# A change to a kernel

A Trainium2 kernel in Tile. Each change is traced through the code before it is run; then its result is given, and at the end why.

## The inputs

The reference program's inputs, by name, type and shape:

~~~text
x: float32 [1, 128, 256]
ctx_768: float32 [1, 12544, 192]
L0_xattn_Wq: float32 [256, 256]
L0_xattn_bq: float32 [256]
L0_xattn_Wk: float32 [192, 256]
L0_xattn_bk: float32 [256]
L0_xattn_Wv: float32 [192, 256]
L0_xattn_bv: float32 [256]
L0_xattn_W1: float32 [256, 512]
L0_xattn_b1: float32 [512]
L0_xattn_W2: float32 [512, 256]
L0_xattn_b2: float32 [256]
L0_attn_c_attn_w: float32 [256, 768]
L0_attn_c_attn_b: float32 [768]
L0_attn_c_proj_w: float32 [256, 256]
L0_attn_c_proj_b: float32 [256]
L0_ffn_Wg: float32 [256, 8]
L0_ffn_bg: float32 [8]
L0_ffn_W1: float32 [8, 256, 1024]
L0_ffn_b1: float32 [8, 1024]
L0_ffn_W2: float32 [8, 1024, 256]
L0_ffn_b2: float32 [8, 256]
L1_xattn_Wq: float32 [256, 1024]
L1_xattn_Wk: float32 [192, 1024]
L1_xattn_Wv: float32 [192, 1024]
L1_xattn_Wo: float32 [1024, 256]
L1_xattn_bo: float32 [256]
L1_attn_W: float32 [256, 256]
L1_ffn_router_kernel_DE: float32 [256, 8]
L1_ffn_kernel_gating_EDF: float32 [8, 256, 512]
L1_ffn_kernel_up_EDF: float32 [8, 256, 512]
L1_ffn_kernel_down_EFD: float32 [8, 512, 256]
~~~

## The kernel

This version passes the check below. Parts that the changes do not touch are left out, as marked.

~~~python
from contextlib import ExitStack, contextmanager
import concourse.bass as bass
import concourse.tile as tile
from concourse import mybir
from concourse.masks import make_identity
from concourse._compat import with_exitstack
F32 = mybir.dt.float32
AF = mybir.ActivationFunctionType
ALU = mybir.AluOpType
AX = mybir.AxisListType
P = 128
D = 256
C = 192
SK = 12544
NH = 16
NE = 8
KB = 512
SB = 1024
RING = 27
EPS = 1e-5
ROW_BV, ROW_XB2, ROW_AV, ROW_PROJ, ROW_BO, ROW_BG = 0, 256, 512, 768, 1024, 1280
ROWS = 1288
COL_BQ, COL_BK, COL_XB1, COL_AQK, COL_B1 = 0, 2, 4, 8, 12
COLS = 76
@with_exitstack
def perceiver(ctx: ExitStack, tc: tile.TileContext, a: dict, out: bass.AP):
    nc = tc.nc
    const = ctx.enter_context(tc.tile_pool(name="const", bufs=1))
    ring = ctx.enter_context(tc.tile_pool(name="ring", bufs=RING))
    xp = ctx.enter_context(tc.tile_pool(name="xp", bufs=2))
    small = ctx.enter_context(tc.tile_pool(name="small", bufs=4))
    banks = {}
    @contextmanager
    def psum_pool(name, w):
        with tc.tile_pool(name=name, bufs=2, space=bass.MemoryType.PSUM) as pool:
            banks["pool"], banks["w"] = pool, w
            yield pool
    def ps_s(name):
        return banks["pool"].tile([P, 2, KB], F32, tag="s", name=name)
    def ps_w(name):
        return banks["pool"].tile([P, KB], F32, tag="w", name=name, bufs=banks["w"])
    def slot(name):
        return ring.tile([P, 2 * KB], F32, tag="p", name=name)
    def slot_weight(name, ap):
        k, n = ap.shape
        t = slot(name)[:, : (k // P) * n].rearrange("p (c n) -> p c n", n=n)
        nc.sync.dma_start(t, ap.rearrange("(c p) n -> p c n", p=P))
        return t
    ps_wide, ps_t, ps_mm = ps_s, ps_w, ps_w
    x = xp.tile([P, D], F32, tag="x", name="x0")
    nc.sync.dma_start(x, a["x"][0])
    def weight(pool, name, ap, tag=None):
        k, n = ap.shape
        t = pool.tile([P, k // P, n], F32, tag=tag or name, name=name)
        nc.sync.dma_start(t, ap.rearrange("(c p) n -> p c n", p=P))
        return t
    def context_weight(pool, name, ap):
        n = ap.shape[1]
        lo = pool.tile([P, n], F32, tag=name + "_lo", name=name + "_lo")
        hi = pool.tile([P, n], F32, tag=name + "_hi", name=name + "_hi")
        nc.sync.dma_start(lo, ap[0:P, :])
        nc.sync.dma_start(hi[0:64, :], ap[P:C, :])
        nc.sync.dma_start(hi[64:P, :], ap[P:C, :])
        return lo, hi
    ident = const.tile([P, P], F32, name="ident")
    make_identity(nc, ident)
    ones = const.tile([P, P], F32, name="ones")
    nc.gpsimd.memset(ones, 1.0)
    headmask = const.tile([P, 8], F32, name="headmask")
# ... lines 70 to 78 left out
    parity = const.tile([P, 2], F32, name="parity")
    for u in range(2):
        nc.vector.tensor_reduce(
            parity[:, u : u + 1], headmask.rearrange("p (i u) -> p u i", u=2)[:, u, :], AX.X, ALU.add
        )
    causal = const.tile([P, P], F32, name="causal")
# ... lines 85 to 89 left out
    rank = const.tile([P, NE], F32, name="rank")
    for e in range(NE):
        nc.gpsimd.memset(rank[:, e : e + 1], float(NE - e))
    eps = const.tile([P, 1], F32, name="eps")
    nc.gpsimd.memset(eps, EPS)
    rows = const.tile([1, ROWS], F32, name="rows")
    cols = const.tile([P, COLS], F32, name="cols")
    nc.sync.dma_start(cols, a["cols"])
    nc.sync.dma_start(rows, a["rows"])
    def add_row(ps, off, n, start=False, rows=rows):
        nc.tensor.matmul(ps, ones[0:1, :], rows[0:1, off : off + n], start=start, stop=True)
    def layernorm(x, name):
        stats = small.tile([P, nc.vector.BN_STATS_DIM], F32, tag="bnst", name=name + "_st")
        nc.vector.bn_stats(stats, x)
        mv = small.tile([P, nc.vector.BN_AGGR_DIM], F32, tag="bnmv", name=name + "_mv")
        nc.vector.bn_aggr(mv, stats)
        std = small.tile([P, 1], F32, tag="std", name=name + "_std")
        nc.scalar.activation(std, mv[:, 1:2], AF.Sqrt, bias=eps)
        rstd = small.tile([P, 1], F32, tag="rstd", name=name + "_rstd")
        nc.vector.reciprocal(rstd, std)
        xn = xp.tile([P, D], F32, tag="xn", name=name)
        nc.vector.tensor_scalar(xn, x, mv[:, 0:1], rstd, ALU.subtract, ALU.mult)
        return xn, transposed(xp, xn, 2, name + "T", tag="xnT")
    def transposed(pool, t, n, name, tag):
        tT = pool.tile([P, n, P], F32, tag=tag, name=name)
        for g in range(0, n, 4):
            m = min(4, n - g)
            pt = ps_t(f"{name}_ps{g}")
            for i in range(m):
                nc.tensor.transpose(pt[:, i * P : (i + 1) * P], t[:, (g + i) * P : (g + i + 1) * P], ident)
            nc.vector.tensor_copy(tT[:, g : g + m, :].rearrange("p c n -> p (c n)"), pt[:, : m * P])
        return tT
    def residual(x, ps, name):
        y = xp.tile([P, D], F32, tag="x", name=name)
        nc.vector.tensor_tensor(y, ps, x, ALU.add)
        return y
    def block_diagonal(pool, qT, chunk, qbd):
        nc.vector.tensor_tensor(
            qbd[:, 8 * chunk : 8 * chunk + 8, :],
            qT.unsqueeze(1).to_broadcast([P, 8, P]),
            headmask.unsqueeze(2).to_broadcast([P, 8, P]),
            ALU.mult,
        )
    def normalised(pool, acc, hd, name):
        rden = small.tile([P, NH], F32, tag="rden", name=name + "_rden")
        nc.vector.reciprocal(rden, acc[:, :, hd])
        o = pool.tile([P, NH, hd], F32, tag="o", name=name)
        nc.vector.tensor_tensor(
            o, acc[:, :, 0:hd], rden.unsqueeze(2).to_broadcast([P, NH, hd]), ALU.mult
        )
        return o.rearrange("p h d -> p (h d)")
    NS = (SK + SB - 1) // SB
    def load_context(pool, name, s, bufs):
        k0 = s * SB
        n = min(SB, SK - k0)
        h = n // 2
        lo = pool.tile([P, SB], F32, tag="ctx_lo", name=name + "_lo", bufs=bufs)
        hi = pool.tile([P, SB // 2], F32, tag="ctx_hi", name=name + "_hi", bufs=bufs)
        nc.sync.dma_start(lo[:, :n], a["ctxT"][0:P, k0 : k0 + n])
        for r in range(2):
            nc.sync.dma_start(
                hi[64 * r : 64 * r + 64, :h], a["ctxT"][P:C, k0 + r * h : k0 + (r + 1) * h]
            )
        return lo, hi, h
    def project_keys(name, wk, cx, j):
        lo, hi, h = cx
        ps = [ps_w(f"{name}_{r}") for r in range(2)]
        js = slice(j * P, (j + 1) * P)
        def tiled():
            for r in range(2):
                rs = slice(64 * r, 64 * r + 64)
                nc.tensor.matmul(ps[r][:, :h], wk[1][rs, js], hi[rs, :h], start=True, stop=False)
        def whole(r):
            nc.tensor.matmul(ps[r][:, :h], wk[0][:, js], lo[:, r * h : (r + 1) * h], start=False, stop=True)
        return ps, tiled, whole
    def project_values(name, wv, cx, j):
        lo, hi, h = cx
        ps = [ps_w(f"{name}_{r}") for r in range(2)]
        js = slice(j * P, (j + 1) * P)
        def tiled():
            for kc in range(h // P):
                ks = slice(kc * P, (kc + 1) * P)
                for r in range(2):
                    rs = slice(64 * r, 64 * r + 64)
                    nc.tensor.matmul(
                        ps[r][:, ks], hi[rs, ks], wv[1][rs, js], start=(kc == 0), stop=False,
                        skip_group_check=True,
                    )
        def whole(r):
            for kc in range(h // P):
                nc.tensor.matmul(
                    ps[r][:, kc * P : (kc + 1) * P], lo[:, r * h + kc * P : r * h + (kc + 1) * P],
                    wv[0][:, js], start=False, stop=True, skip_group_check=True,
                )
        return ps, tiled, whole
    def turned(pt, src):
        m = src.shape[1]
        for i in range(m):
            nc.tensor.transpose(pt[:, i * P : (i + 1) * P], src[:, i, :], ident)
        return pt[:, : m * P].rearrange("p (m q) -> p m q", q=P)
    def spread_column(dst, col):
        nc.tensor.transpose(dst, col.to_broadcast([P, P]), ident)
    def evacuated(i, dst, src):
        if i:
            nc.scalar.copy(dst, src)
        else:
            nc.vector.tensor_copy(dst, src)
    def router(logits, name):
        nmax = small.tile([P, 1], F32, tag="r_nmax", name=name + "_nmax")
        nc.vector.tensor_reduce(nmax, logits, AX.X, ALU.max, negate=True)
        pr = small.tile([P, NE], F32, tag="r_e", name=name + "_e")
        nc.scalar.activation(pr, logits, AF.Exp, bias=nmax)
        tot = small.tile([P, 1], F32, tag="r_tot", name=name + "_tot")
        nc.vector.tensor_reduce(tot, pr, AX.X, ALU.add)
        rtot = small.tile([P, 1], F32, tag="r_rtot", name=name + "_rtot")
        nc.vector.reciprocal(rtot, tot)
        prob = small.tile([P, NE], F32, tag="r_p", name=name + "_p")
        nc.vector.tensor_scalar(prob, pr, rtot, None, ALU.mult)
        best = []
        for i in range(2):
            m = small.tile([P, 1], F32, tag=f"r_m{i}", name=f"{name}_m{i}")
            nc.vector.tensor_reduce(m, prob, AX.X, ALU.max)
            at = small.tile([P, NE], F32, tag=f"r_at{i}", name=f"{name}_at{i}")
            nc.vector.scalar_tensor_tensor(at, prob, m, rank, ALU.is_equal, ALU.mult)
            first = small.tile([P, 1], F32, tag=f"r_first{i}", name=f"{name}_first{i}")
            nc.vector.tensor_reduce(first, at, AX.X, ALU.max)
            oh = small.tile([P, NE], F32, tag=f"r_oh{i}", name=f"{name}_oh{i}")
            nc.vector.tensor_scalar(oh, at, first, None, ALU.is_equal)
            best.append((m, oh))
            if i == 0:
                rest = small.tile([P, NE], F32, tag="r_rest", name=name + "_rest")
# ... lines 221 to 223 left out
    def combined(best, ws, scale, name):
        w = small.tile([P, NE], F32, tag="r_w", name=name + "_w")
        nc.vector.tensor_scalar(w, best[0][1], ws[0], None, ALU.mult)
        w2 = small.tile([P, NE], F32, tag="r_w2", name=name + "_w2")
        nc.vector.scalar_tensor_tensor(w2, best[1][1], ws[1], w, ALU.mult, ALU.add)
        w3 = small.tile([P, NE], F32, tag="r_w3", name=name + "_w3")
        nc.vector.tensor_scalar(w3, w2, scale, None, ALU.mult)
        return w3
    with tc.tile_pool(name="l0w", bufs=1) as lw:
        xwq = slot_weight("xwq", a["L0_xattn_Wq"])
        xwk = context_weight(lw, "xwk", a["L0_xattn_Wk"])
        xwv = context_weight(lw, "xwv", a["L0_xattn_Wv"])
        with psum_pool("ps0", 2) as pp, tc.tile_pool(name="l0x", bufs=1) as work:
            AHEAD, LAG = 4, 13
            NV = 5
            sbs = [(j, s) for j in range(2) for s in range(NS)]
            groups = [(m, g) for m, (j, s) in enumerate(sbs) for g in range(min(SB, SK - s * SB) // 256)]
            per_octet = len(groups) // 2
            first = [t % per_octet % 10 == 0 for t in range(len(groups))]
            last = [t + 1 == len(groups) or first[t + 1] for t in range(len(groups))]
            range_of, start_of = [], []
            for t in range(len(groups)):
                if first[t]:
                    start_of.append(t)
                range_of.append(len(start_of) - 1)
            last_of = [t for t in range(len(groups)) if last[t]]
            kTs, ps, mx, folded, spreads, kept, os, deferred = {}, {}, {}, {}, {}, {}, {}, {}
            vs = [work.tile([P, 8, 152], F32, name=f"x0_v{i}") for i in range(NV)]
            for v in vs:
                nc.gpsimd.memset(v, 1.0)
            NR = len(start_of)
            accs = work.tile([P, NR, 8, 17], F32, name="x0_accs")
            negmax = work.tile([P, NR, 8], F32, name="x0_negmax")
            ctxs = {}
            _, xnT = layernorm(x, "ln0")
            pb = ps_mm("bvb_ps")
            add_row(pb[:, :D], ROW_BV, D, start=True)
            bvb = work.tile([P, D], F32, name="bvb")
            nc.vector.tensor_copy(bvb, pb[:, :D])
            qz = work.tile([P, 2, 2, P], F32, name="x0_qz")
            for j in range(2):
                pq = ps_mm(f"x0_pq{j}")
# ... lines 266 to 269 left out
                qT = work.tile([P, P], F32, tag="qT", name=f"x0_qT{j}", bufs=2)
# ... lines 271 to 275 left out
            def pieces(t):
                if t >= len(groups):
                    return []
                m, g = groups[t]
                j, s = sbs[m]
                if g == 0:
                    ctxs[m] = load_context(work, f"x0_ctx{m}", s, 2)
                    kTs[m] = work.tile([P, SB], F32, tag="kT", name=f"x0_kT{m}", bufs=3)
                lo, hi, h = ctxs[m]
                v = vs[m % NV]
                bias = cols[:, COL_BK + j : COL_BK + j + 1]
                work_of = {"k": ([], [], []), "v": ([], [], [])}
                def keys_out(r, src):
                    nc.vector.tensor_scalar(kTs[m][:, r * h : (r + 1) * h], src[:, :h], bias, None, ALU.add)
                def values_out(r, src):
                    n = h // P
                    nc.vector.tensor_copy(
                        v[:, r * n : (r + 1) * n, 0:136].rearrange("p k (h d) -> p k h d", d=17)[:, :, :, 0:16],
                        src[:, :h].rearrange("p (k h d) -> p k h d", h=8, d=16),
                    )
                def first_half(kind, make, w, evacuate):
                    unit = make(f"x0_{kind}{m}", w, ctxs[m], j)
                    tiled, whole, out = work_of[kind]
                    tiled.append(unit[1])
                    whole.append(lambda: unit[2](0))
                    out.append(lambda: evacuate(0, unit[0][0]))
                    deferred[m, kind] = lambda: unit[2](1), lambda: evacuate(1, unit[0][1])
                def second_half(kind):
                    for part, f in zip(work_of[kind][1:], deferred.pop((m, kind))):
                        part.append(f)
                short = s == NS - 1
                if g == 0:
                    first_half("k", project_keys, xwk, keys_out)
                if g == 1 or short:
                    second_half("k")
                if g == 2 or short:
                    first_half("v", project_values, xwv, values_out)
                if g == 3 or short:
                    second_half("v")
                return [f for kind in "kv" for part in work_of[kind] for f in part]
            def scores(t):
                m, g = groups[t]
                st = [ps_s(f"x0_s{t}_{k}") for k in range(2)]
                for c in range(2):
                    ks = slice((2 * g + c) * P, (2 * g + c + 1) * P)
                    for i in range(4):
                        rs = slice(32 * i, 32 * i + 32)
                        nc.tensor.matmul(
                            st[i // 2][:, i % 2, 256 * c : 256 * c + 256], kTs[m][rs, ks],
                            qz[rs, sbs[m][0]].rearrange("p u q -> p (u q)"), start=True, stop=True,
                        )
                return st
            def keep(t, st):
                b = range_of[t]
                ps[t] = [slot(f"x0_p{t}_{k}") for k in range(2)]
                if t == start_of[b] + 1:
                    mx[b] = work.tile([P, 2, 2, KB], F32, tag="mx", name=f"x0_mx{b}")
                for k in range(2):
                    nc.scalar.copy(ps[t][k], st[k].rearrange("p a n -> p (a n)"))
                    if first[t]:
                        continue
                    m = mx[b][:, 1 - k]
                    old = ps[t - 1][1 - k].rearrange("p (a n) -> p a n", a=2) if t == start_of[b] + 1 else m
                    nc.vector.tensor_tensor(m, st[1 - k], old, ALU.max)
            def fold(b):
                folded[b] = work.tile([P, 2, 2, 256], F32, tag="folded", name=f"x0_folded{b}")
                for k in (1, 0):
                    m = mx[b][:, k].rearrange("p a (c n) -> p a c n", c=2)
                    nc.vector.tensor_tensor(folded[b][:, k], m[:, :, 0], m[:, :, 1], ALU.max)
            def bank_m(name):
                return pp.tile([P, KB], F32, tag="m", name=name, bufs=1)
            def range_maximum(b):
                free = last_of[b] - LAG + 4 >= start_of[b]
                for k in (1, 0):
                    pt = bank_m(f"x0_mt{b}_1") if k and free else ps_w(f"x0_mt{b}_{k}")
                    pt = turned(pt, folded[b][:, k].rearrange("p a (u q) -> p (a u) q", q=P))
                    nc.vector.tensor_reduce(
                        negmax[:, b].rearrange("p (u i) -> p i u", u=2)[:, 2 * k : 2 * k + 2],
                        pt.rearrange("p (a u) q -> p a u q", u=2), AX.X, ALU.max, negate=True,
                    )
            def range_spread(b):
                pbs = [x.rearrange("p (a n) -> p a n", a=2) for x in (ps_w(f"x0_mb{b}"), bank_m(f"x0_m{b}"))]
                kept[b] = pbs[1]
                for k in range(2):
                    for i in range(2):
                        for u in range(2):
                            h = 4 * u + 2 * k + i
                            spread_column(pbs[k][:, i, u * P : (u + 1) * P], negmax[:, b, h : h + 1])
                return pbs
            def range_spread_out(b, pbs):
                spreads[b] = work.tile([P, 3, 256], F32, tag="spread", name=f"x0_spread{b}", bufs=2)
                for k in range(2):
                    n = 2 - k
                    nc.scalar.copy(spreads[b][:, 2 * k : 2 * k + n], pbs[k][:, :n])
            def shares(t):
                return (2, 1) if t + LAG - 1 < len(groups) else (2, 0)
            def shift(engine, t, k, banks, by):
                if banks.stop > banks.start:
                    v = ps[t][k].rearrange("p (a c n) -> p a c n", a=2, c=2)[:, banks]
                    n = banks.stop - banks.start
                    engine.tensor_tensor(v, v, by[:, banks].unsqueeze(2).to_broadcast([P, n, 2, 256]), ALU.add)
            def shifted_gpsimd(t):
                for k in range(2):
                    shift(nc.gpsimd, t, k, slice(0, shares(t)[k]), spreads[range_of[t]][:, 2 * k :])
            def shifted_vector(t):
                shift(nc.vector, t, 1, slice(shares(t)[1], 2), kept[range_of[t]])
            def exponent(t, k):
                nc.scalar.activation(ps[t][k], ps[t][k], AF.Exp)
            def attend(t):
                m, g = groups[t]
                b = range_of[t]
                if first[t]:
                    os[b] = pp.tile([P, KB], F32, tag="o", name=f"x0_o{b}", bufs=1)
                p = ps.pop(t)
                v = vs[m % NV]
                for c in range(2):
                    for u in range(2):
                        for i in range(4):
                            n0 = KB * (i % 2) + 256 * c + P * u
                            nc.tensor.matmul(
                                os[b][32 * i : 32 * i + 32, u * P : (u + 1) * P],
                                v[:, 2 * g + c, 17 * (2 * i + u) : 17 * (2 * i + u) + 32],
                                p[i // 2][:, n0 : n0 + P],
                                start=(first[t] and c == 0 and u == 0), stop=(last[t] and c == 1),
                                skip_group_check=True,
                            )
            def collected(b):
                oT = work.tile([P, 2, P], F32, tag="oT", name=f"x0_oT{b}", bufs=1)
                nc.vector.tensor_copy(oT.rearrange("p u q -> p (u q)"), os.pop(b)[:, 0:256])
                return oT
            def gather(b, oT):
                pt = turned(ps_w(f"x0_ot{b}"), oT)
                nc.vector.tensor_copy(
                    accs[:, b].rearrange("p (u i) d -> p u i d", u=2),
                    pt.rearrange("p u (i d) -> p u i d", i=4)[:, :, :, 0:17],
                )
            with tc.manual_schedule():
                for t in range(AHEAD):
                    for f in pieces(t):
                        f()
                oTs = {}
                for t in range(len(groups) + LAG + 1):
                    e, o = t - LAG + 1, t - LAG
                    e = e if 0 <= e < len(groups) else None
                    o = o if 0 <= o < len(groups) else None
                    st = scores(t) if t < len(groups) else None
                    b = range_of[t - 2] if 2 <= t < len(groups) + 2 and last[t - 2] else None
                    spread = range_spread(b) if b is not None else None
                    if o is not None:
                        attend(o)
                    if e is not None:
                        shifted_gpsimd(e)
                        if first[e]:
                            shifted_vector(e)
                    if t < len(groups):
                        keep(t, st)
                    if b is not None:
                        range_spread_out(b, spread)
                    if e is not None:
                        for k in range(2):
                            exponent(e, k)
                    if 0 <= t - LAG + 2 < len(groups) and not first[t - LAG + 2]:
                        shifted_vector(t - LAG + 2)
                    if 1 <= t < len(groups) + 1 and last[t - 1]:
                        fold(range_of[t - 1])
                        range_maximum(range_of[t - 1])
                    if o is not None and last[o]:
                        oTs[range_of[o]] = collected(range_of[o])
                    for f in pieces(t + AHEAD):
                        f()
                    if t > LAG and last[t - LAG - 1]:
                        b = range_of[t - LAG - 1]
                        gather(b, oTs.pop(b))
                nr = NR // 2
                acc = work.tile([P, 2, 8, 17], F32, name="x0_acc")
                allneg = small.tile([P, 2, 8], F32, tag="allneg", name="x0_allneg")
                by_octet = negmax.rearrange("p (j b) h -> p j b h", j=2)
                nc.vector.tensor_reduce(allneg, by_octet.rearrange("p j b h -> p j h b"), AX.X, ALU.min)
                fall = work.tile([P, 2, nr, 8], F32, name="x0_fall")
                nc.vector.tensor_tensor(
                    fall, allneg.unsqueeze(2).to_broadcast([P, 2, nr, 8]), by_octet, ALU.subtract
                )
                nc.scalar.activation(fall, fall, AF.Exp)
                nc.vector.tensor_tensor(
                    accs, accs, fall.rearrange("p j b h -> p (j b) h").unsqueeze(3).to_broadcast([P, NR, 8, 17]),
                    ALU.mult,
                )
                for j in range(2):
                    nc.vector.tensor_reduce(
                        acc[:, j].rearrange("p h d -> p (h d)"),
                        accs[:, j * nr : (j + 1) * nr].rearrange("p b h d -> p (h d) b"), AX.X, ALU.add,
                    )
            xw1 = slot_weight("xw1", a["L0_xattn_W1"])
# ... lines 469 to 472 left out
            for j in range(2):
                rden = small.tile([P, 8], F32, tag="rden", name=f"x0_rden{j}")
# ... lines 475 to 491 left out
            for f in range(4):
                nc.vector.tensor_scalar(
                    hT[:, f, :], ph[:, f * P : (f + 1) * P], cols[:, COL_XB1 + f : COL_XB1 + f + 1], 0.0,
                    ALU.add, ALU.max,
                )
            py = ps_mm("x0_py")
# ... lines 498 to 502 left out
        with tc.tile_pool(name="l0a", bufs=1) as work:
            _, xnT = layernorm(x, "ln1")
            qbd = work.tile([P, NH, P], F32, tag="qbd", name="a0_qbd")
            kT = work.tile([P, 2, P], F32, name="a0_kT")
            for j in range(4):
# ... lines 508 to 513 left out
                if j < 2:
                    qT = work.tile([P, P], F32, tag="qT", name=f"a0_qT{j}", bufs=2)
                    nc.vector.tensor_scalar(qT, pq[:, :P], b, 0.25, ALU.add, ALU.mult)
                    block_diagonal(work, qT, j, qbd)
                else:
                    nc.scalar.activation(kT[:, j - 2, :], pq[:, :P], AF.Identity, bias=b)
            pv = ps_mm("a0_pv")
# ... lines 521 to 523 left out
            v = work.tile([P, NH, 17], F32, name="a0_v")
            nc.gpsimd.memset(v[:, :, 16:17], 1.0)
            nc.vector.tensor_copy(v[:, :, 0:16], pv[:, :D].rearrange("p (h d) -> p h d", d=16))
            acc = work.tile([P, NH, 17], F32, name="a0_acc")
            for g in range(2):
                st = ps_wide(f"a0_s{g}").rearrange("p a (b n) -> p (a b) n", n=P)
                for e in range(8):
                    nc.tensor.matmul(st[:, e, :], qbd[:, 8 * g + e, :], kT[:, g, :], start=True, stop=True)
                sm = work.tile([P, 8, P], F32, tag="sm", name=f"a0_sm{g}", bufs=2)
                nc.vector.tensor_tensor(sm, st, causal.unsqueeze(1).to_broadcast([P, 8, P]), ALU.add)
                nmax = small.tile([P, 8], F32, tag="a_nmax", name=f"a0_nmax{g}")
                nc.vector.tensor_reduce(nmax, sm, AX.X, ALU.max, negate=True)
                sh = work.tile([P, 8, P], F32, tag="sh", name=f"a0_sh{g}", bufs=2)
                nc.vector.tensor_tensor(sh, sm, nmax.unsqueeze(2).to_broadcast([P, 8, P]), ALU.add)
                p = work.tile([P, 8, P], F32, tag="ap", name=f"a0_p{g}", bufs=2)
# ... lines 539 to 541 left out
                for e in range(8):
                    nc.tensor.matmul(
                        av[:, e * 17 : (e + 1) * 17], pT[:, e, :], v[:, 8 * g + e, :], start=True, stop=True
                    )
                nc.vector.tensor_copy(
# ... lines 547 to 555 left out
    lw = ctx.enter_context(tc.tile_pool(name="l1w", bufs=1))
# ... lines 557 to 559 left out
    with tc.tile_pool(name="l0f", bufs=2) as work:
# ... lines 561 to 563 left out
        _, xnT = layernorm(x, "ln2")
# ... lines 565 to 569 left out
        den = small.tile([P, 1], F32, tag="den", name="f0_den")
        nc.vector.tensor_scalar(den, best[0][0], best[1][0], 1e-6, ALU.add, ALU.add)
        rden = small.tile([P, 1], F32, tag="rden1", name="f0_rden")
        nc.vector.reciprocal(rden, den)
        we = combined(best, (best[0][0], best[1][0]), rden, "f0")
        for e in range(NE):
            w1 = [slot_weight(f"f0_w1_{e}_{c}", a["L0_ffn_W1"][e, c * P : (c + 1) * P]) for c in range(2)]
            w2 = [slot_weight(f"f0_w2_{e}_{c}", a["L0_ffn_W2"][e, c * 512 : (c + 1) * 512]) for c in range(2)]
            st = ps_wide(f"f0_h{e}").rearrange("p a (b n) -> p (a b) n", n=P)
            for f in range(8):
                for c in range(2):
                    nc.tensor.matmul(
                        st[:, f, :], w1[c][:, 0, f * P : (f + 1) * P], xnT[:, c, :], start=(c == 0), stop=(c == 1)
                    )
            hb = work.tile([P, 8, P], F32, tag="hb", name=f"f0_hb{e}")
            b1 = cols[:, COL_B1 + 8 * e : COL_B1 + 8 * e + 8]
            nc.vector.tensor_tensor(hb, st, b1.unsqueeze(2).to_broadcast([P, 8, P]), ALU.add)
            hT = work.tile([P, 8, P], F32, tag="hT", name=f"f0_hT{e}")
            nc.scalar.activation(hT, hb, AF.Gelu_apprx_tanh)
# ... lines 589 to 592 left out
            y = xp.tile([P, D], F32, tag="x", name=f"x3_{e}")
            nc.vector.scalar_tensor_tensor(y, py[:, :D], we[:, e : e + 1], x, ALU.mult, ALU.add)
            x = y
    with tc.tile_pool(name="l1x", bufs=1) as work:
        ywk = context_weight(work, "ywk", a["L1_xattn_Wk"])
        ywv = context_weight(work, "ywv", a["L1_xattn_Wv"])
        PASSES, LAG = NH // 2, NS + 1
        periods = [(j, s) for j in range(PASSES) for s in range(NS)]
        NP = len(periods)
        ctxs, kTs, vs, ps, mx, sums, spreads, os = {}, {}, {}, {}, {}, {}, {}, {}
        folded, negm = {}, {}
        _, xnT = layernorm(x, "ln3")
        ywq = [slot_weight(f"ywq{c}", a["L1_xattn_Wq"][c * P : (c + 1) * P]) for c in range(2)]
        qT = work.tile([P, 8, P], F32, name="x1_qT")
# ... lines 607 to 618 left out
        oT = work.tile([P, 8, P], F32, name="x1_oT")
        def tiles_of(s):
            n = min(SB, SK - s * SB) // P
            return [(0, 4), (4, 4)] if n == 8 else [(0, n)]
        def context(t):
            ctxs[t] = load_context(work, f"x1_ctx{t}", (t + 1) % NS, 2)
        def keys(t):
            j, s = periods[t]
            kTs[t] = work.tile([P, SB], F32, tag="kT", name=f"x1_kT{t}", bufs=2)
# ... lines 628 to 630 left out
            def out(r):
                dst = kTs[t][:, r * h : (r + 1) * h]
                if r:
                    nc.scalar.copy(dst, pk[r][:, :h])
                else:
                    nc.vector.tensor_copy(dst, pk[r][:, :h])
            return tiled, whole, out
        def values(t):
            j, s = periods[t]
            vs[t] = work.tile([P, 8, P], F32, tag="v", name=f"x1_v{t}", bufs=3)
            cx = ctxs[t + LAG - 2]
            n = cx[2] // P
            pv, tiled, whole = project_values(f"x1_v{t}", ywv, cx, j)
            def out(r):
                nc.scalar.copy(
                    vs[t][:, r * n : (r + 1) * n, :].rearrange("p k d -> p (k d)"), pv[r][:, : n * P]
                )
            return tiled, whole, out
        def scores(t):
            j, s = periods[t]
            sts = []
            for i, (c0, n) in enumerate(tiles_of(s)):
                st = ps_s(f"x1_s{t}_{i}")
                for c in range(n):
                    ks = slice((c0 + c) * P, (c0 + c + 1) * P)
                    for u in range(2):
                        rs = slice(64 * u, 64 * u + 64)
                        nc.tensor.matmul(
                            st[:, u, c * P : (c + 1) * P], kTs[t][rs, ks], qT[rs, j, :], start=True, stop=True
                        )
                sts.append(st[:, :, : n * P])
            return sts
        def scores_kept(p, n):
            return p.rearrange("p (a n) -> p a n", a=2)[:, :, : n * P]
        def keep(t, sts, between=None):
            j, s = periods[t]
            ps[t] = [slot(f"x1_p{t}_{i}") for i in range(len(sts))]
            if s == 0:
                mx[j] = work.tile([P, 2, KB], F32, tag="mx", name=f"x1_mx{j}")
            def copy(i):
                nc.scalar.copy(scores_kept(ps[t][i], sts[i].shape[2] // P), sts[i])
            def maximum(i):
                n = sts[i].shape[2] // P
                if s == 0 and i == 0:
                    return
                old = scores_kept(ps[t][0], 4) if s == 0 else mx[j][:, :, : n * P]
                nc.vector.tensor_tensor(mx[j][:, :, : n * P], sts[i], old, ALU.max)
            copy(0)
            if between is not None:
                between()
            if len(sts) == 2:
                maximum(1)
                copy(1)
            maximum(0)
        def fold(j):
            folded[j] = work.tile([P, 2, P], F32, tag="folded", name=f"x1_folded{j}")
            nc.vector.tensor_reduce(folded[j], mx[j].rearrange("p a (c q) -> p a q c", q=P), AX.X, ALU.max)
        def pass_maximum(j):
            pt = turned(ps_w(f"x1_mt{j}"), folded[j])
            negm[j] = small.tile([P, 2], F32, tag="negm", name=f"x1_negm{j}")
            nc.vector.tensor_reduce(negm[j], pt, AX.X, ALU.max, negate=True)
        def pass_spread(j):
            spreads[j] = work.tile([P, 2, P], F32, tag="spread", name=f"x1_spread{j}", bufs=2)
            pb = ps_w(f"x1_mb{j}")
            for u in range(2):
                spread_column(pb[:, u * P : (u + 1) * P], negm[j][:, u : u + 1])
            nc.scalar.copy(spreads[j].rearrange("p u q -> p (u q)"), pb[:, : 2 * P])
        def shifted(t):
            j, s = periods[t]
            for p, (c0, n) in zip(ps[t], tiles_of(s)):
                v = p.rearrange("p (a c q) -> p a c q", a=2, q=P)[:, :, :n, :]
                engine = nc.gpsimd if j < PASSES - 1 else nc.vector
                engine.tensor_tensor(
                    v, v, spreads[j].unsqueeze(2).to_broadcast([P, 2, n, P]), ALU.add
                )
        def exponents(t):
            j, s = periods[t]
            for p, (c0, n) in zip(ps[t], tiles_of(s)):
                v = scores_kept(p, n)
                nc.scalar.activation(v, v, AF.Exp)
        def attend(t):
            j, s = periods[t]
            o = ps_w(f"x1_o{t}")
            total = sum(n for c0, n in tiles_of(s))
            for p, (c0, n) in zip(ps[t], tiles_of(s)):
                for c in range(n):
                    for u in range(2):
                        us = slice(64 * u, 64 * u + 64)
                        n0 = KB * u + c * P
                        nc.tensor.matmul(
                            o[us, 0:P], vs[t][:, c0 + c, us], p[:, n0 : n0 + P], start=(c0 + c == 0),
                            stop=(c0 + c == total - 1), skip_group_check=True,
                        )
            return o
        def added(t, i):
            j, s = periods[t]
            tiles = tiles_of(s)
            if i >= len(tiles):
                return
            p, n = ps[t][i], tiles[i][1]
            if j == PASSES - 1:
                if s == 0 and i == 0:
                    sums[j] = work.tile([P, 2, KB], F32, tag="wide", name=f"x1_sums{t}")
                    return
                dst = sums[j][:, :, : n * P]
                old = scores_kept(ps[t][0], 4) if s == 0 else dst
                nc.vector.tensor_tensor(dst, scores_kept(p, n), old, ALU.add)
                return
            v = p.rearrange("p (a c q) -> p a q c", a=2, q=P)[:, :, :, :n]
            part = work.tile([P, 2, P], F32, tag="part", name=f"x1_part{t}_{i}", bufs=3)
            nc.vector.tensor_reduce(part, v, AX.X, ALU.add)
            if s == 0 and i == 0:
                sums[j] = part
                return
            total = work.tile([P, 2, P], F32, tag="sums", name=f"x1_sums{t}_{i}", bufs=2)
            nc.gpsimd.tensor_tensor(total, sums[j], part, ALU.add)
            sums[j] = total
        def attended(t, o):
            j, s = periods[t]
            if s == 0:
                os[j] = work.tile([P, P], F32, tag="o", name=f"x1_oacc{j}", bufs=2)
                nc.vector.tensor_copy(os[j], o[:, 0:P])
            else:
                nc.vector.tensor_tensor(os[j], o[:, 0:P], os[j], ALU.add)
        def pass_end(j):
            pd = ps_w(f"x1_den{j}")
            n = sums[j].shape[2] // P
            for c in range(n):
                for u in range(2):
                    nc.tensor.matmul(
                        pd[64 * u : 64 * u + 64, 0:P], ones[:, 0:64], sums[j][:, u, c * P : (c + 1) * P],
                        start=(c == 0), stop=(c == n - 1), skip_group_check=True,
                    )
            nc.vector.reciprocal(pd[:, 0:P], pd[:, 0:P])
            nc.vector.tensor_tensor(oT[:, j, :], os[j], pd[:, 0:P], ALU.mult)
        with tc.manual_schedule():
            context(-1)
# ... lines 768 to 771 left out
            for r in range(2):
                evict(r)
            for t in range(NP + LAG):
                before, live = t - LAG, t < NP
                e = before + 1
                end = live and periods[t][1] == NS - 1
                o = attend(before) if 0 <= before else None
                if 0 < t <= NP and periods[t - 1][1] == NS - 1:
                    pass_spread(periods[t - 1][0])
                if t + 1 < NP or 0 <= e + 1 < NP:
                    context(t)
                k = keys(t + 1) if t + 1 < NP else None
                v = values(e + 1) if 0 <= e + 1 < NP else None
                if k and not v:
                    k[0]()
                    k[1](0)
                    k[1](1)
                    k[2](0)
                    k[2](1)
                sts = scores(t) if live else None
                if v:
                    if k:
                        k[0]()
                    v[0]()
                if 0 <= e < NP and periods[e][1] == 0:
                    shifted(e)
                if 0 <= e + 1 < NP and periods[e + 1][1]:
                    shifted(e + 1)
                late = 0 <= e < NP and periods[e][1] < 2
                if 0 <= e < NP and not late:
                    exponents(e)
                if o is not None:
                    added(before, 0)
                    if not end:
                        added(before, 1)
                    attended(before, o)
                short = k and v and periods[t + 1][1] == NS - 1
                def evicted():
                    k[2](1)
                    for r in range(2):
                        v[2](r)
# ... lines 813 to 816 left out
                if live:
                    keep(t, sts, evicted if short else None)
                if end:
                    fold(periods[t][0])
                if late:
                    exponents(e)
                if short:
                    k[2](0)
                elif k and v:
                    for r in range(2):
                        k[1](r)
# ... lines 828 to 844 left out
        py = ps_mm("x1_py")
# ... lines 846 to 849 left out
    with tc.tile_pool(name="l1a", bufs=1) as work:
# ... lines 851 to 854 left out
        wsum = work.tile([P, D], F32, name="a1_wsum")
        nc.scalar.copy(wsum, pc[:, :D])
        ps = ps_mm("a1_ps")
        for c in range(2):
            nc.tensor.matmul(ps[:, :P], xnT[:, c, :], xnT[:, c, :], start=(c == 0), stop=(c == 1))
        nmax = small.tile([P, 1], F32, tag="s_nmax", name="a1_nmax")
        nc.vector.tensor_reduce(nmax, ps[:, :P], AX.X, ALU.max, negate=True)
        nb = small.tile([P, 1], F32, tag="s_nb", name="a1_nb")
        nc.vector.tensor_scalar(nb, nmax, 1.0 / 16.0, None, ALU.mult)
        ex = work.tile([P, P], F32, name="a1_e")
        nc.scalar.activation(ex, ps[:, :P], AF.Exp, bias=nb, scale=1.0 / 16.0)
        tot = small.tile([P, 1], F32, tag="s_tot", name="a1_tot")
        nc.vector.tensor_reduce(tot, ex, AX.X, ALU.add)
        rtot = small.tile([P, 1], F32, tag="s_rtot", name="a1_rtot")
        nc.vector.reciprocal(rtot, tot)
        pr = work.tile([P, P], F32, name="a1_p")
        nc.vector.tensor_scalar(pr, ex, rtot, None, ALU.mult)
        vac = work.tile([P, P], F32, name="a1_vac")
        nc.vector.scalar_tensor_tensor(vac, pr, 0.01, pr, ALU.is_lt, ALU.mult)
        vs = small.tile([P, 1], F32, tag="s_vs", name="a1_vs")
        nc.vector.tensor_reduce(vs, vac, AX.X, ALU.add)
        sp = work.tile([P, P], F32, name="a1_sp")
        nc.vector.tensor_tensor(sp, pr, vac, ALU.subtract)
        ss = small.tile([P, 1], F32, tag="s_ss", name="a1_ss")
        nc.vector.tensor_reduce(ss, sp, AX.X, ALU.add)
        ss1 = small.tile([P, 1], F32, tag="s_ss1", name="a1_ss1")
        nc.vector.tensor_scalar(ss1, ss, 1e-9, None, ALU.add)
        rs = small.tile([P, 1], F32, tag="s_rs", name="a1_rs")
        nc.vector.reciprocal(rs, ss1)
        spn = work.tile([P, P], F32, name="a1_spn")
# ... lines 885 to 889 left out
        vs1 = small.tile([P, 1], F32, tag="s_vs1", name="a1_vs1")
        nc.vector.tensor_scalar(vs1, vs, 0.01, None, ALU.mult)
        y = xp.tile([P, D], F32, tag="x", name="x5")
        nc.vector.scalar_tensor_tensor(y, wsum, vs1, x, ALU.mult, ALU.add)
        x = y
    with tc.tile_pool(name="l1f", bufs=2) as work:
        _, xnT = layernorm(x, "ln5")
# ... lines 897 to 900 left out
        dif = small.tile([P, 1], F32, tag="dif", name="f1_dif")
        nc.vector.tensor_tensor(dif, best[1][0], best[0][0], ALU.subtract)
        e2 = small.tile([P, 1], F32, tag="e2", name="f1_e2")
        nc.scalar.activation(e2, dif, AF.Exp)
        den = small.tile([P, 1], F32, tag="den", name="f1_den")
        nc.vector.tensor_scalar(den, e2, 1.0, None, ALU.add)
        rden = small.tile([P, 1], F32, tag="rden1", name="f1_rden")
        nc.vector.reciprocal(rden, den)
        we = combined(best, (1.0, e2), rden, "f1")
        for e in range(NE):
# ... lines 911 to 920 left out
            act = work.tile([P, 512], F32, tag="act", name=f"f1_act{e}")
            nc.scalar.activation(act, st[:, 0, :], AF.Silu)
            fuse = work.tile([P, 4, P], F32, tag="fuse", name=f"f1_fuse{e}")
# ... lines 924 to 927 left out
            y = xp.tile([P, D], F32, tag="x", name=f"x6_{e}")
# ... lines 929 to 931 left out
_AS_GIVEN = [
# ... lines 933 to 937 left out
def kernel(**inputs):
# ... lines 939 to 962 left out
    for name, v in lay.items():
        v = np.ascontiguousarray(v)
        arrays[f"in_{name}_dram"] = v
        aps[name] = nc.dram_tensor(
            f"in_{name}_dram", v.shape, mybir.dt.from_np(v.dtype), kind="ExternalInput"
        ).ap()
    out = nc.dram_tensor("out_0_dram", (1, P, D), F32, kind="ExternalOutput").ap()
# ... lines 970 to 974 left out
~~~

## The check

Each version is built for the chip and then run in the instruction-level simulator with its race detector on. The run must end, and the outputs must be finite and agree with the reference within bounds. A version can fail by a data race, a semaphore race, a deadlock, NaN or inf, wrong values, a read of memory that it has not written, or a refusal by the build. The simulator fills memory that was never written with NaN and refuses most reads of bytes that still belong to an earlier tile. Tile gives a tile its slot at its first write; tiles of one tag take their slots in the order in which the code first writes them, while other ready work may be reordered; a deadlock over slots is found when the kernel is built.

## Change 1, to the kernel above

~~~diff
--- before.py
+++ after.py
@@ -16,7 +16,7 @@
 NE = 8
 KB = 512
 SB = 1024
-RING = 27
+RING = 28
 EPS = 1e-5
 ROW_BV, ROW_XB2, ROW_AV, ROW_PROJ, ROW_BO, ROW_BG = 0, 256, 512, 768, 1024, 1280
 ROWS = 1288
@@ -247,7 +247,7 @@
                     start_of.append(t)
                 range_of.append(len(start_of) - 1)
             last_of = [t for t in range(len(groups)) if last[t]]
-            kTs, ps, mx, folded, spreads, kept, os, deferred = {}, {}, {}, {}, {}, {}, {}, {}
+            kTs, ps, mx, spreads, kept, os, deferred = {}, {}, {}, {}, {}, {}, {}
             vs = [work.tile([P, 8, 152], F32, name=f"x0_v{i}") for i in range(NV)]
             for v in vs:
                 nc.gpsimd.memset(v, 1.0)
@@ -336,26 +336,33 @@
                         continue
                     m = mx[b][:, 1 - k]
                     old = ps[t - 1][1 - k].rearrange("p (a n) -> p a n", a=2) if t == start_of[b] + 1 else m
-                    nc.vector.tensor_tensor(m, st[1 - k], old, ALU.max)
+                    if b:
+                        nc.vector.tensor_tensor(m, st[1 - k], old, ALU.max)
+                if b == 0 and not first[t]:
+                    for k in range(2):
+                        m = mx[b][:, k]
+                        new, old = (ps[i][k].rearrange("p (a n) -> p a n", a=2) for i in (t, t - 1))
+                        nc.vector.tensor_tensor(m, new, old if t == 1 else m, ALU.max)
             def fold(b):
-                folded[b] = work.tile([P, 2, 2, 256], F32, tag="folded", name=f"x0_folded{b}")
                 for k in (1, 0):
                     m = mx[b][:, k].rearrange("p a (c n) -> p a c n", c=2)
-                    nc.vector.tensor_tensor(folded[b][:, k], m[:, :, 0], m[:, :, 1], ALU.max)
+                    nc.vector.tensor_tensor(m[:, :, 0], m[:, :, 0], m[:, :, 1], ALU.max)
             def bank_m(name):
                 return pp.tile([P, KB], F32, tag="m", name=name, bufs=1)
             def range_maximum(b):
-                free = last_of[b] - LAG + 4 >= start_of[b]
                 for k in (1, 0):
-                    pt = bank_m(f"x0_mt{b}_1") if k and free else ps_w(f"x0_mt{b}_{k}")
-                    pt = turned(pt, folded[b][:, k].rearrange("p a (u q) -> p (a u) q", q=P))
+                    pt = bank_m(f"x0_mt{b}_1") if k and b < NR - 1 else ps_w(f"x0_mt{b}_{k}")
+                    for a in range(2):
+                        for u in range(2):
+                            n0 = (2 * a + u) * P
+                            nc.tensor.transpose(pt[:, n0 : n0 + P], mx[b][:, k, a, u * P : (u + 1) * P], ident)
                     nc.vector.tensor_reduce(
                         negmax[:, b].rearrange("p (u i) -> p i u", u=2)[:, 2 * k : 2 * k + 2],
-                        pt.rearrange("p (a u) q -> p a u q", u=2), AX.X, ALU.max, negate=True,
+                        pt.rearrange("p (a u q) -> p a u q", a=2, u=2), AX.X, ALU.max, negate=True,
                     )
             def range_spread(b):
                 pbs = [x.rearrange("p (a n) -> p a n", a=2) for x in (ps_w(f"x0_mb{b}"), bank_m(f"x0_m{b}"))]
-                kept[b] = pbs[1]
+                kept[b] = pbs
                 for k in range(2):
                     for i in range(2):
                         for u in range(2):
@@ -368,6 +375,8 @@
                     n = 2 - k
                     nc.scalar.copy(spreads[b][:, 2 * k : 2 * k + n], pbs[k][:, :n])
             def shares(t):
+                if range_of[t] == NR - 1:
+                    return 1, 0
                 return (2, 1) if t + LAG - 1 < len(groups) else (2, 0)
             def shift(engine, t, k, banks, by):
                 if banks.stop > banks.start:
@@ -378,7 +387,8 @@
                 for k in range(2):
                     shift(nc.gpsimd, t, k, slice(0, shares(t)[k]), spreads[range_of[t]][:, 2 * k :])
             def shifted_vector(t):
-                shift(nc.vector, t, 1, slice(shares(t)[1], 2), kept[range_of[t]])
+                for k in range(2):
+                    shift(nc.vector, t, k, slice(shares(t)[k], 2), kept[range_of[t]][k])
             def exponent(t, k):
                 nc.scalar.activation(ps[t][k], ps[t][k], AF.Exp)
             def attend(t):
@@ -414,38 +424,46 @@
                     for f in pieces(t):
                         f()
                 oTs = {}
+                turned_at = {max(l + 1, l0 + LAG - 3): b for b, (l0, l) in enumerate(zip(start_of, last_of))}
+                turned_at = {(t if b < NR - 1 else last_of[b] + 1): b for t, b in turned_at.items()}
                 for t in range(len(groups) + LAG + 1):
                     e, o = t - LAG + 1, t - LAG
                     e = e if 0 <= e < len(groups) else None
                     o = o if 0 <= o < len(groups) else None
                     st = scores(t) if t < len(groups) else None
-                    b = range_of[t - 2] if 2 <= t < len(groups) + 2 and last[t - 2] else None
-                    spread = range_spread(b) if b is not None else None
-                    if o is not None:
-                        attend(o)
+                    b = turned_at.get(t - 1)
+                    spread = range_spread(b) if b is not None and b < NR - 1 else None
                     if e is not None:
                         shifted_gpsimd(e)
                         if first[e]:
                             shifted_vector(e)
                     if t < len(groups):
                         keep(t, st)
-                    if b is not None:
+                    if spread:
                         range_spread_out(b, spread)
                     if e is not None:
                         for k in range(2):
                             exponent(e, k)
+                    if t in turned_at and last_of[turned_at[t]] + 1 == t:
+                        fold(turned_at[t])
                     if 0 <= t - LAG + 2 < len(groups) and not first[t - LAG + 2]:
                         shifted_vector(t - LAG + 2)
-                    if 1 <= t < len(groups) + 1 and last[t - 1]:
-                        fold(range_of[t - 1])
-                        range_maximum(range_of[t - 1])
-                    if o is not None and last[o]:
-                        oTs[range_of[o]] = collected(range_of[o])
                     for f in pieces(t + AHEAD):
                         f()
+                    if o is not None:
+                        attend(o)
+                        if last[o]:
+                            oTs[range_of[o]] = collected(range_of[o])
+                    if t in turned_at:
+                        if last_of[turned_at[t]] + 1 < t:
+                            fold(turned_at[t])
+                        range_maximum(turned_at[t])
                     if t > LAG and last[t - LAG - 1]:
-                        b = range_of[t - LAG - 1]
-                        gather(b, oTs.pop(b))
+                        g = range_of[t - LAG - 1]
+                        gather(g, oTs.pop(g))
+                    if b == NR - 1:
+                        spread = range_spread(b)
+                        range_spread_out(b, spread)
                 nr = NR // 2
                 acc = work.tile([P, 2, 8, 17], F32, name="x0_acc")
                 allneg = small.tile([P, 2, 8], F32, tag="allneg", name="x0_allneg")
~~~

### Trace

1. Hunks in order.
   - `RING` goes 27 to 28, so tag "p" gains one 4 KiB slot.
   - `folded` is dropped, a [P,2,2,256] tile.
   - `keep`: range 0 takes its maximum from the SBUF copies in `ps`.
   - `fold` writes in place into `mx[b]`.
   - `range_maximum` transposes straight from `mx[b]`; its bank is "m" for `b < NR - 1`, else "w".
   - `kept[b]` holds both spread banks.
   - `shares` gives (1, 0) for the last range; `shifted_vector` loops over k.
   - The loop is driven by `turned_at`. `attend` moves behind `keep` and `pieces`, and `range_maximum` moves behind `pieces`.

2. Constants. SK = 12544 gives NS = 13, and the last block has 256 keys, so 1 group. `per_octet` is 12*4+1 = 49, with 98 groups in all. `start_of` = 0, 10, 20, 30, 40, 49, 59, 69, 79, 89. `last_of` = 9, 19, 29, 39, 48, 58, 68, 78, 88, 97. NR = 10. Ranges 4 and 9 have nine groups, the others ten.

3. `turned_at` by hand from `max(l + 1, l0 + LAG - 3)`: range 0 max(10,10) = 10, range 3 max(40,40) = 40, range 4 max(49,50) = 50, range 5 max(59,59) = 59, range 8 = 89, and range 9 is reset to 98. Spreads come one period later: 11, 41, 51, 60, 90 and 99.

4. Ring: can 28 slots hold the moved `attend`? At `keep(t)` the groups t-13 to t-1 are live, which is 26 slots, and two more make 28. `attend(t-13)` pops later in the same period, before the next `keep`. `xwq` also came from the ring, but its use belongs to the query setup ahead of the loop. The count fits exactly. Space while pool `l0x` is open: +4096 bytes for the slot, -4096 bytes for `folded`; no growth there.

5. Range 0 in `keep`: are the operands written? At t = 1 both `nc.scalar.copy(ps[t][k], ...)` precede the new block, `ps[0]` is popped only at t = 13, and t = 1 writes `mx[0]` for both k before t = 2 reads it. All operands are [P,2,512] in SBUF from partition 0, which VectorE may read. Shifts of group 0 start at t = 12, so the copies are still raw scores.

6. Bank "m", one buffer. `m{b}` is last read by `shifted_vector(last_of[b])` at t = last_of[b] + 11: 20 for range 0, 50 for range 3, 59 for range 4, 99 for range 8. `mt{b+1}_1` is written by `range_maximum` at 20, 50 and 59, later in the iteration than `shifted_vector`. Range 9 keeps `mt9_1` off bank "m", and `m9` comes at the end of t = 99. The one-period delay of range 4 is what makes t = 50 work here.

7. Bank "w", two buffers. Between an even and an odd piece one half (r = 1) is held, so one slot is free for `mt{b}_0` or `mb{b}`, each drained before the next request. For range 9 `pieces` is empty from t = 94. `mb9` lives from 99 to `shifted_vector(97)` at t = 108; `x0_ot8` at t = 102 uses the other slot and `x0_ot9` comes at t = 111. No shortage. The last-range split is complete: GpSimd takes half 0 of k = 0 from SBUF `spreads`, VectorE the rest, so GpSimd reads no PSUM.

8. Tag "mx": how many buffers? `mx[b] = work.tile([P, 2, 2, KB], F32, tag="mx", name=f"x0_mx{b}")` gives no `bufs`, and `work` is `tc.tile_pool(name="l0x", bufs=1)`. One slot. Formerly `fold` at t = last + 1 was the last reader; now the transposes of `range_maximum` are.
   - Range 0: `fold(0)` and `range_maximum(0)` at t = 10. `mx[1]` is first written by `keep(11)`. In order.
   - Range 8: `fold(8)` and its turn at 89, `mx[9]` first written at 90. In order.
   - Range 4: the turn is at t = 50. `keep(50)` has b = range_of[50] = 5 and `t == start_of[b] + 1` (49 + 1), so it makes `mx[5]` and writes it with `nc.vector.tensor_tensor(m, st[1 - k], old, ALU.max)`.

9. Where does `fold(4)` stand in t = 50? `last_of[4] + 1` is 49, so the early `== t` test fails and the late one, `if last_of[turned_at[t]] + 1 < t`, fires after `attend`. Both come after `keep(t, st)`. So VectorE's write of `mx[5]` needs the slot of `mx[4]`. That slot is released only after `fold(4)`, which stands later on VectorE, and after the PE transposes that need the fold. The loop is under `tc.manual_schedule()`, whose name and use indicate that written order is kept, and VectorE is strict FIFO by the Trainium skill's PSUM page. The write waits for work queued behind itself: a cycle, found at build.

10. Remaining place: `attend` now after `pieces`, with five `vs` tiles reused by hand. Block m in 13 to 16 starts at group 4m-3, so `second_half("v")` (g = 3) runs in iteration 4m-4. Block m-5's last group 4(m-5)+3 is attended at 4m-4 too. Example t = 48: `pieces(52)` writes `vs[3][:, 4:8]` for m = 13, then `attend(35)` reads `vs[3][:, 6]` and `[:, 7]` for m = 8. The earlier block's values are overwritten before use. Dependencies follow written order, so this is no race; groups 35, 39, 43 and 47 would be weighted with octet 1's values, a finite error.
    Other blocks are clear: m = 11 writes at 43 against a last read at 40; m = 18 writes at 68 against 65.

11. `os`, one buffer: `collected` follows the last `attend` in the same period and the next range's `attend` is a period later. Closed. `if b == NR - 1` is safe because the gather index is now `g`.

12. Weighing. Two faults stand. The single "mx" slot at t = 50 blocks the build itself, on the written order; the overwritten values would show only in a run. The forecast is a deadlock over the "mx" slot; if the builder could hoist `fold(4)` and its transposes, wrong values would be next.

Verdict before the run: it deadlocks (chance of passing: 5 in 100).

### Result

The version deadlocked.

~~~text
DeadlockException: Deadlock detected!
Tile x0_ctx16_lo_2725 (needed by I-2727, InstDMACopy from kernel.py::148) is waiting for a slot of tag 'ctx_lo' of pool 'l0x' (bufs=2); all of that tag's slots are held by x0_ctx14_lo_2326, x0_ctx15_lo_2538.
Tile x0_mx5_2368 (needed by I-2370, InstTensorTensor from kernel.py::340) is waiting for a slot of tag 'mx' of pool 'l0x' (bufs=1); all of that tag's slots are held by x0_mx4_1936.
If the tiles on a line above must be live at the same time, raise bufs= for their tag or give some of them another tag.
  line 988, in kernel: with tile.TileContext(nc) as tc:
~~~

## Trying a fix

Steps 8 and 9 found this: `x0_mx5` waits at t = 50 on the one `mx` slot, held by `x0_mx4`; the `ctx_lo` line follows from that stall. Range 4 must turn at 49, through bank "w". Step 10's overwritten `vs` needs `attend` before `pieces`.

~~~diff
--- before.py
+++ after.py
@@ -352,5 +352,6 @@
             def range_maximum(b):
                 for k in (1, 0):
-                    pt = bank_m(f"x0_mt{b}_1") if k and b < NR - 1 else ps_w(f"x0_mt{b}_{k}")
+                    free = last_of[b] - LAG + 4 >= start_of[b]
+                    pt = bank_m(f"x0_mt{b}_1") if k and free else ps_w(f"x0_mt{b}_{k}")
                     for a in range(2):
                         for u in range(2):
@@ -425,6 +426,5 @@
                         f()
                 oTs = {}
-                turned_at = {max(l + 1, l0 + LAG - 3): b for b, (l0, l) in enumerate(zip(start_of, last_of))}
-                turned_at = {(t if b < NR - 1 else last_of[b] + 1): b for t, b in turned_at.items()}
+                turned_at = {l + 1: b for b, l in enumerate(last_of)}
                 for t in range(len(groups) + LAG + 1):
                     e, o = t - LAG + 1, t - LAG
@@ -449,10 +449,10 @@
                     if 0 <= t - LAG + 2 < len(groups) and not first[t - LAG + 2]:
                         shifted_vector(t - LAG + 2)
-                    for f in pieces(t + AHEAD):
-                        f()
                     if o is not None:
                         attend(o)
                         if last[o]:
                             oTs[range_of[o]] = collected(range_of[o])
+                    for f in pieces(t + AHEAD):
+                        f()
                     if t in turned_at:
                         if last_of[turned_at[t]] + 1 < t:
~~~

At t = 49 the fold and transposes of range 4 precede `keep(50)`, so `mx` needs one slot and no space is added. Both `mt4` tiles pass in turn through the free "w" slot. The risk is bank "m": `m4` waits at t = 50 for `shifted_vector(39)`, which depends on no later TensorE work; the passing kernel has that wait too. `attend(35)` now reads `vs[3]` before its overwrite. Left-out lines are the remaining doubt. Chance of passing: 88 in 100.

The patched version passed the check.

The pass confirms the two moves together; neither was run alone, nor was the patched version run on a chip. The patch cures the fault. "must turn at 49" is likely too strong, but raising `bufs=`, which the message also offers, is no way out here: a second `mx` slot takes 8192 bytes more a partition, and the open pools leave no such room. Range 4's delayed turn is given up, and `attend` precedes `pieces` in every period, though shared `vs` tiles call for that only at t = 48, 52, 56 and 60.

## Why change 1 failed

A tag with one buffer gives its slot to the next tile only after every use of the earlier tile, so a reader queued behind the next first write on VectorE closes a cycle; the single buffer comes from `tc.tile_pool(name="l0x", bufs=1)`. Before the change, `fold(range_of[t - 1])` was the last reader, at last + 1, and the transposes read `folded`.

The second fault follows another rule: Tile keeps the written order of accesses to a `vs` tile reused by hand, so values written before an earlier block's last `attend`, into the part of the tile that this `attend` has still to read, replace what it should read, without a race. There `attend(o)` stood ahead of `pieces` before the change.

On a chip. The build stops while the instructions are being ordered, so no program exists and nothing reaches a chip.

The trace in hindsight. The forecast of a deadlock over "mx" was right, and steps 8 and 9 decided it. Step 9's claim that written order is kept was inferred from the name `manual_schedule`; the reported wait agrees. Step 1 gives bank "m" to `range_maximum` for every `b < NR - 1`, but in the code only `k = 1` takes it; step 7 rightly puts `mt{b}_0` on "w". Step 4's remark on `xwq` rests on left-out lines. The trace did not foresee the `x0_ctx16_lo` line.

Step 10's second fault recounts correctly, but no run showed its effect.

To carry over. When a change delays the last use of a tile, work out for every range, the short one especially, whether the first write of the tile that takes its slot is now written before that use, and if so whether the use is itself queued behind that write on its engine or waits for work queued behind it. Being written ahead of that use does not by itself make a cycle: `m4` is written ahead of the last reader of `m3` at t = 50, and the version passes.
